# A change to a kernel

A Trainium2 kernel in Tile. Each change is traced through the code before it is run; then its result is given, and at the end why.

## The inputs

The reference program's inputs, by name, type and shape:

~~~text
L0_attn_a_x: float32 [8, 256, 128]
L0_attn_a_w_q: float32 [128, 64]
L0_attn_a_w_k: float32 [128, 64]
L0_attn_a_w_v1: float32 [128, 64]
L0_attn_a_w_v2: float32 [64, 128]
L0_attn_b_W_theta: float32 [32, 128]
L0_attn_b_W_phi: float32 [32, 128]
L0_attn_b_W_g: float32 [128, 128]
L0_ffn_router_w: float32 [8, 128]
L0_ffn_router_b: float32 [8]
L0_ffn_w1: float32 [8, 128, 512]
L0_ffn_b1: float32 [8, 512]
L0_ffn_w2: float32 [8, 512, 128]
L0_ffn_b2: float32 [8, 128]
L0_ffn_gamma: float32 [128]
L0_ffn_beta: float32 [128]
L1_attn_a_q_w: float32 [128, 128]
L1_attn_a_q_b: float32 [128]
L1_attn_a_k_w: float32 [128, 128]
L1_attn_a_k_b: float32 [128]
L1_attn_a_v_w: float32 [128, 256]
L1_attn_a_v_b: float32 [256]
L1_attn_a_g_w: float32 [128, 256]
L1_attn_a_g_b: float32 [256]
L1_attn_a_o_w: float32 [256, 128]
L1_attn_a_o_b: float32 [128]
L1_attn_b_Wq: float32 [128, 128]
L1_attn_b_Aq: float32 [128, 8]
L1_attn_b_Bq: float32 [8, 128]
L1_attn_b_Wk: float32 [128, 128]
L1_attn_b_Ak: float32 [128, 8]
L1_attn_b_Bk: float32 [8, 128]
L1_attn_b_Wv: float32 [128, 128]
L1_attn_b_Av: float32 [128, 8]
L1_attn_b_Bv: float32 [8, 128]
L1_attn_b_Wo: float32 [128, 128]
L1_attn_b_bo: float32 [128]
L1_ffn_w_gate: int32 [384, 128]
L1_ffn_w_up: int32 [384, 128]
L1_ffn_w_down: int32 [128, 384]
~~~

## The kernel

This version passes the check below. Parts that the changes do not touch are left out, as marked.

~~~python
from collections import deque
from contextlib import ExitStack
import numpy as np
import concourse.bass as bass
import concourse.tile as tile
from concourse import mybir
from concourse.masks import make_identity
from concourse._compat import with_exitstack
F32 = mybir.dt.float32
I32 = mybir.dt.int32
AF = mybir.ActivationFunctionType
ALU = mybir.AluOpType
AX = mybir.AxisListType
P = 128
B, S, D = 8, 256, 128
GROUPS = 4
NT = 4
N = NT * P
HEADS = 16
KDIM = 8
VDIM = 16
VONE = VDIM + 1
ONES = VDIM
HV = HEADS * VONE
WORK = 576
EPS = 1e-5
MASKED = -1e30
PE, ACT, DVE, POOL, SP = "pe", "act", "dve", "pool", "sp"
HANDOFF = {PE: 0.3, ACT: 0.2, DVE: 0.2, POOL: 0.25, SP: 2.3}
TABLE_LOAD = 1.3
class Thread:
    def __init__(self, steps, rank, t, last):
        self.steps, self.rank, self.t, self.last = steps, rank, t, last
        self.done, self.joiners = False, []
    def after(self, engine=None):
        return self.t + (HANDOFF[self.last] if self.last not in (None, engine) else 0.0)
class Store:
    def __init__(self, items, strict):
        self.items = [(0.0, n, item) for n, item in enumerate(items)]
        self.waiting, self.strict = [], strict
    def next(self):
        times = sorted(i[0] for i in self.items)
        best = None
        asked = sorted((w for w in self.waiting), key=lambda w: (w[0].rank, w[1]))
        for w in asked:
            if len(times) >= w[2]:
# ... lines 47 to 55 left out
class Plan:
    def __init__(self):
        self.free = {e: 0.0 for e in (PE, ACT, DVE, POOL, SP)}
        self.steps = {e: [] for e in self.free}
        self.stores, self.untils, self.sleeping = [], [], []
        self.table = None
        self.current = None
        self.count = 0
        self.now = 0.0
    def store(self, items, strict=False):
        s = Store(items, strict)
        self.stores.append(s)
        return s
    def spawn(self, steps, rank=None):
        c = self.current
        th = Thread(steps, c.rank if rank is None else rank, c.t if c else 0.0, c.last if c else None)
        self.resume(th, None)
        return th
    def start(self, steps, rank, us):
        def later():
            yield wake(us)
            yield from steps
        self.spawn(later(), rank)
    def put(self, store, *items):
        for item in items:
            self.count += 1
            store.items.append((self.current.after(), self.count, item))
    def resume(self, th, value):
        outer, self.current = self.current, th
# ... lines 85 to 92 left out
        self.current = outer
# ... lines 94 to 98 left out
        elif kind == "get":
            want[1].waiting.append((th, self.count, want[2]))
        elif kind == "join":
            th.join = want[1]
# ... lines 103 to 109 left out
    def joined(self, th):
        if th.join and all(j.done for j in th.join):
            th.t, th.last = max([th.after()] + [j.after() for j in th.join]), None
            th.join = None
            th.ready_to_go = True
            self.go.append(th)
    def run(self):
        self.go = []
        while True:
# ... lines 119 to 121 left out
            if fired:
# ... lines 123 to 125 left out
                self.resume(u[0], None)
                continue
            best = None
            if self.sleeping:
                best = (min(self.sleeping)[0], None, None)
            for e, queue in self.steps.items():
                if queue:
                    start = max(self.free[e], min(q[0] for q in queue))
                    if best is None or start < best[0]:
                        best = (start, e, None)
            for s in self.stores:
                found = s.next()
                if found and (best is None or found[0] < best[0]):
                    best = (found[0], None, s)
            if best is None:
                break
            start, e, s = best
            self.now = max(self.now, start)
            if e is None and s is None:
                nap = min(self.sleeping)
                self.sleeping.remove(nap)
                nap[2].t, nap[2].last = max(nap[2].t, start), None
                self.resume(nap[2], None)
                continue
            if s is not None:
                s.items.sort(key=lambda i: i[:2])
                w = s.next()[1]
                s.waiting.remove(w)
                got = [s.items.pop(0)[2] for _ in range(w[2])]
                w[0].t, w[0].last = start, None
                self.resume(w[0], got[0] if w[2] == 1 else got)
                continue
            able = [q for q in self.steps[e] if q[0] <= start]
            q = min(able, key=lambda q: (q[4] not in (None, self.table), q[1].rank, q[2]))
            _, th, _, us, table = q
            for queue in self.steps.values():
                queue[:] = [r for r in queue if r[1] is not th]
            if table not in (None, self.table):
                us += TABLE_LOAD
                self.table = table
# ... lines 166 to 168 left out
        stuck = [s.waiting for s in self.stores if s.waiting] + self.untils
        assert not stuck, f"the plan is stuck at {self.now}: {stuck}"
def step(engine, us, table=None):
    return ("step", ((engine, us, table),))
def either(*choices):
    return ("step", tuple((e, us, None) for e, us in choices))
def get(store, n=1):
    return ("get", store, n)
def join(threads):
    return ("join", list(threads))
def until(condition):
    return ("until", condition)
def wake(us):
    return ("at", us)
@with_exitstack
def hybrid(ctx: ExitStack, tc: tile.TileContext, t: dict, out: bass.AP):
    nc = tc.nc
    plan = Plan()
    put, spawn = plan.put, plan.spawn
    const = ctx.enter_context(tc.tile_pool(name="const", bufs=1))
    psum = ctx.enter_context(tc.tile_pool(name="psum", bufs=1, space=bass.MemoryType.PSUM))
    def buffer(name, shape, dtype=F32):
        return const.tile(shape, dtype, tag=name, name=name)
    def buffers(name, n, shape):
        return plan.store([buffer(f"{name}{i}", shape) for i in range(n)])
    def load(name, shape, src=None, dtype=F32):
        tl = buffer(f"c_{name}", shape, dtype)
        nc.sync.dma_start(tl, t[name] if src is None else src)
        plan.free[SP] += 0.5
        return tl
    def load_row(name, n):
        tl = buffer(f"c_{name}", [P, n])
        nc.scalar.dma_start(tl, t[name].partition_broadcast(P))
        return tl
# ... lines 203 to 205 left out
    for g in range(GROUPS):
        x.append(buffer(f"x{g}", [P, NT, D]))
    nc.sync.dma_start(x[0], x_in[0])
    a_t = load("a_t", [64, 3, P])
# ... lines 210 to 218 left out
    w_ret_vg = load("r_vg", [P, 512])
    own_head = load("r_own", [P, HEADS, VONE])
    w_ret_o = load("r_o", [P, 2, D], t["r_o"].rearrange("(c p) d -> p c d", p=P))
    wi_gate = load("g_gate", [P, 384], dtype=I32)
# ... lines 223 to 234 left out
    nc.scalar.dma_start(b_ret_qk, t["r_qkb"])
    b_ret_vg = load_row("r_vgb", 512)
    b_ret_o = load_row("r_ob", D)
    b_lora_o = load_row("l_ob", D)
    ident = buffer("ident", [P, P])
    make_identity(nc, ident)
    minus_half = buffer("mhalf", [P, NT])
    nc.gpsimd.memset(minus_half, -0.5)
    causal_add = buffer("causal_add", [P, 3, P])
    nc.gpsimd.memset(causal_add, 0.0)
    for c in (0, 2):
        nc.gpsimd.affine_select(
            out=causal_add[:, c, :], in_=causal_add[:, c, :], compare_op=ALU.is_ge,
            fill=MASKED, base=0, pattern=[[-1, P]], channel_multiplier=1,
        )
    causal_add = causal_add.rearrange("p a b -> p (a b)")
    plan.free[POOL], plan.free[ACT] = 4.5, 8.0
    banks = [psum.tile([P, N], F32, tag=f"bank{i}", name=f"bank{i}") for i in range(4)]
    twins = [psum.tile([P, 2, N], F32, tag=f"twin{i}", name=f"twin{i}") for i in range(2)]
    of_twins = [tw[:, k, :] for tw in twins for k in range(2)]
    bank = plan.store(banks + of_twins, strict=True)
    first_twin, second_twin = plan.store([]), plan.store([])
    work = buffers("work", 31, [P, WORK])
    small = buffers("small", 16, [P, P])
    probs = buffers("probs", 6, [P, 2, N])
    wide = buffers("wide", 4, [P, 2, N])
    r_spread = buffers("r_spread", 2, [P, 4, 2, S])
    l_spread = buffers("l_spread", 2, [P, 4, 2, S])
    r_values = buffers("r_values", 3, [P, 2, HV + KDIM * 2])
    l_values = buffers("l_values", 3, [P, 2, HV + KDIM * 2])
    chunk_mul = buffer("chunk_mul", [P, 64])
    made = {}
    def view(buf, pattern, n=N, **sizes):
        return buf[:, :n].rearrange(pattern, **sizes)
    def flat(tl):
        return tl.rearrange("p a b -> p (a b)")
    def tokens(row, n):
        return row.unsqueeze(1).to_broadcast([P, n, row.shape[1]])
    def spread_over(a, n):
        return a.unsqueeze(2).to_broadcast([P, a.shape[1], n])
    def copied(dst, src, us):
        e = yield either((ACT, us), (DVE, us + 0.1))
        (nc.scalar.copy if e == ACT else nc.vector.tensor_copy)(dst, src)
    def constants():
        yield step(POOL, 1.2)
        for e in range(2):
            half = slice(64 * e, 64 * e + 64)
            nc.gpsimd.memset(chunk_mul[half, :], 1.0)
            nc.gpsimd.affine_select(
                out=chunk_mul[half, :], in_=chunk_mul[half, :], compare_op=ALU.is_ge,
                fill=0.0, base=0, pattern=[[1, 64]], channel_multiplier=-1,
            )
        for store in (r_values, r_spread, l_values, l_spread):
            for _, _, tl in list(store.items):
                if tl.shape[1] == 2:
                    yield step(POOL, 0.6)
                    nc.gpsimd.memset(tl, 1.0)
                else:
                    for c in range(2):
                        yield step(POOL, 0.95)
                        nc.gpsimd.memset(tl[:, :, c, :], float(c))
        made["constants"] = True
    def causal_weights():
        w = buffer("a_w", [P, 2, P])
        ps = yield get(bank)
        yield step(PE, 0.5)
        nc.tensor.matmul(ps[:, :P], a_t[:, 0, :], a_t[:, 1, :], start=True, stop=True)
        nc.tensor.matmul(ps[:, P : 2 * P], a_t[:, 2, :], a_v2, start=True, stop=True)
        yield step(DVE, 0.6)
        nc.vector.tensor_scalar_mul(w[:, 0, :], ps[:, :P], 0.125)
        nc.vector.tensor_copy(w[:, 1, :], ps[:, P : 2 * P])
        put(bank, ps)
        made["causal"] = w
    def linear_weights():
        w = buffer("b_w", [P, P])
        ps = yield get(bank)
        yield step(PE, 0.3)
        nc.tensor.matmul(ps[:, :P], b_tp[:, 1, :], b_tp[:, 0, :], start=True, stop=True)
        yield step(DVE, 0.3)
        nc.vector.tensor_scalar_mul(w, ps[:, :P], float(D**-0.5))
        put(bank, ps)
        made["linear"] = w
    def retention_weights():
        for w in (w_ret_vg, b_ret_vg):
            yield step(DVE, 0.9)
            v = w[:, : HEADS * VDIM].rearrange("p (h d) -> p h d", h=HEADS)
            mean = buffer("r_mean", [P, HEADS]) if w is w_ret_vg else buffer("r_mean_b", [P, HEADS])
            nc.vector.tensor_reduce(mean, v, AX.X, ALU.add)
            nc.vector.scalar_tensor_tensor(
                v, spread_over(mean, VDIM), -1.0 / VDIM, v, ALU.mult, ALU.add
            )
        made["retention"] = True
    def silu_weights():
        ws = []
        for wi in (wi_gate, wi_up, wi_down):
            w = wi.bitcast(F32)
            yield step(DVE, 0.75)
            nc.vector.tensor_copy(w, wi)
            nc.vector.tensor_scalar_mul(w, w, float(np.float32(1.0 / 127.0)))
            ws.append(w)
        made["silu"] = ws
    def softmax_weights():
        w = w_lora
        ps = yield get(bank)
# ... lines 339 to 351 left out
    def layernorm(src, y):
        s = yield get(small)
        stats = view(s, "p (t c) -> p t c", 24, t=NT)
        mv = s[:, 24:32].rearrange("p (t c) -> p t c", t=NT)
# ... lines 356 to 364 left out
        nc.gpsimd.tensor_tensor(shift, shift, rstd, ALU.mult)
        def half(tiles):
            for i in tiles:
                e = yield either((ACT, 0.32), (DVE, 0.4))
                if e == ACT:
# ... lines 370 to 372 left out
                    )
                else:
                    nc.vector.tensor_scalar(
                        y[:, i, :], src[:, i, :], mv[:, i, 0:1], rstd[:, i : i + 1],
                        ALU.subtract, ALU.mult,
                    )
        yield join([spawn(half(range(2 * k, 2 * k + 2))) for k in range(2)])
        put(small, s)
    def transposed(y):
        yT = yield get(work)
        ps = yield get(bank)
        yield step(PE, 0.46)
        for i in range(NT):
            nc.tensor.transpose(ps[:, i * P : (i + 1) * P], y[:, i, :], ident)
        yield from copied(yT[:, :N], ps, 0.6)
        put(bank, ps)
        return yT
    def normalised(g, keep=False):
        y = yield get(work)
        y4 = view(y, "p (t d) -> p t d", t=NT)
        yield from layernorm(x[g], y4)
        yT = yield from transposed(y4)
        if keep:
            return y, y4, yT
        put(work, y)
        return yT
    def add_row_to(g, row):
        yield step(POOL, 1.27)
        nc.gpsimd.tensor_tensor(x[g], x[g], tokens(row, NT), ALU.add)
    def add_to(g, tiles, ps):
        xs = flat(x[g][:, tiles, :])
        yield step(DVE, 0.16 + 0.135 * (tiles.stop - tiles.start))
        nc.vector.tensor_tensor(xs, ps, xs, ALU.add)
    def by_tiles(ps, w, yT, tiles=range(NT)):
        for n, i in enumerate(tiles):
            nc.tensor.matmul(
                ps[:, n * D : (n + 1) * D], yT[:, i * P : (i + 1) * P], w, start=True, stop=True
            )
# ... lines 411 to 414 left out
        def queries():
            ps = yield get(bank)
            yield step(PE, 0.86)
            nc.tensor.matmul(ps, w[:, 0, :], yT[:, :N], start=True, stop=True)
            yield from copied(q[:, :N], ps, 0.6)
            put(bank, ps)
        def value():
            ps = yield get(bank)
            yield step(PE, 0.86)
            by_tiles(ps, w[:, 1, :], yT)
            yield from copied(values[:, :N], ps, 0.6)
            put(bank, ps)
        def sequence(b):
            at = b * S
            v = view(values, "p (t d) -> p t d", t=NT)
            blocks = ((0, 0, P), (P, P, 3 * P))
            p = yield get(work)
            pT = yield get(work)
            s = yield get(small)
            nmax, sums = s[:, 0:2], s[:, 2:4]
            ps = yield get(bank)
            yield step(PE, 0.65)
            for q0, lo, hi in blocks:
                nc.tensor.matmul(
                    ps[:, lo:hi], q[:, at + q0 : at + q0 + P], yT[:, at : at + hi - lo],
                    start=True, stop=True,
                )
            yield step(DVE, 0.56)
            nc.vector.tensor_tensor(p[:, : 3 * P], ps[:, : 3 * P], causal_add, ALU.add)
            put(bank, ps)
            yield step(DVE, 0.69)
            for i, (q0, lo, hi) in enumerate(blocks):
                nc.vector.tensor_reduce(nmax[:, i : i + 1], p[:, lo:hi], AX.X, ALU.max, negate=True)
            yield step(ACT, 1.3, "exp")
            for i, (q0, lo, hi) in enumerate(blocks):
                nc.scalar.activation(
                    p[:, lo:hi], p[:, lo:hi], AF.Exp, bias=nmax[:, i : i + 1],
                    accum_out=sums[:, i : i + 1],
                )
            ps = yield get(bank)
            yield step(PE, 0.34)
            for i in range(3):
                nc.tensor.transpose(ps[:, i * P : (i + 1) * P], p[:, i * P : (i + 1) * P], ident)
            yield from copied(pT[:, : 3 * P], ps[:, : 3 * P], 0.48)
            put(bank, ps)
            put(work, p)
            yield step(DVE, 0.17)
            nc.vector.reciprocal(sums, sums)
            ps = yield get(bank)
            yield step(PE, 0.65)
            nc.tensor.matmul(ps[:, :P], pT[:, :P], v[:, 2 * b, :], start=True, stop=True)
            nc.tensor.matmul(ps[:, P:S], pT[:, P : 2 * P], v[:, 2 * b, :], start=True, stop=False)
            nc.tensor.matmul(
                ps[:, P:S], pT[:, 2 * P : 3 * P], v[:, 2 * b + 1, :], start=False, stop=True
            )
            put(work, pT)
            yield step(DVE, 0.7)
            for i in range(2):
                xs = x[g][:, 2 * b + i, :]
                nc.vector.scalar_tensor_tensor(
                    xs, ps[:, i * P : (i + 1) * P], sums[:, i : i + 1], xs, ALU.mult, ALU.add
                )
            put(bank, ps)
            put(small, s)
# ... lines 479 to 482 left out
        yield join([spawn(sequence(b)) for b in range(2)])
# ... lines 484 to 505 left out
        ps = yield get(bank)
# ... lines 507 to 515 left out
    def ffn_relu(g):
        y, y4, yT = yield from normalised(g, keep=True)
        h = [None] * 4
        def biases():
            yield step(POOL, 1.27)
            nc.gpsimd.tensor_tensor(y4, y4, tokens(b2, NT), ALU.add)
            yield from add_row_to(g, beta)
        def up(c):
            h[c] = yield get(work)
            ps = yield get(bank)
            yield step(PE, 0.86)
            nc.tensor.matmul(ps, w1[:, c * P : (c + 1) * P], yT[:, :N], start=True, stop=True)
            e = yield either((ACT, 0.69), (DVE, 0.75))
            if e == ACT:
                nc.scalar.activation(h[c][:, :N], ps, AF.Relu, bias=b1[:, c : c + 1])
            else:
                nc.vector.tensor_scalar(h[c][:, :N], ps, b1[:, c : c + 1], 0.0, ALU.add, ALU.max)
            put(bank, ps)
# ... lines 534 to 547 left out
        yield join([spawn(up(c)) for c in range(4)] + [adding])
        put(work, yT)
        yield join([spawn(down(range(2 * k, 2 * k + 2))) for k in range(2)])
        put(work, *h)
        yield from layernorm(y4, y4)
# ... lines 553 to 556 left out
        put(work, y)
    def spread_heads(qk, b, spread):
        for i in range(4):
            yield step(SP, 0.5)
            nc.sync.dma_start(
                spread[32 * i : 32 * i + KDIM], qk[32 * i : 32 * i + 32, :, b * S : (b + 1) * S]
            )
    def newton_root(r, a, t):
        nc.vector.tensor_scalar(
            t.bitcast(I32), a.bitcast(I32), 1, None, ALU.logical_shift_right
        )
        nc.vector.tensor_scalar(
            r.bitcast(I32), t.bitcast(I32), -1.0, float(0x5F3759DF), ALU.mult, ALU.add
        )
        for _ in range(3):
            nc.vector.tensor_tensor(t, r, r, ALU.mult)
            nc.vector.scalar_tensor_tensor(t, t, -0.5, a, ALU.mult, ALU.mult)
            nc.vector.scalar_tensor_tensor(r, t, 1.5, r, ALU.add, ALU.mult)
    def retention(g):
        yT = yield from normalised(g)
        yield until(lambda: "retention" in made and "constants" in made)
        adding = spawn(add_row_to(g, b_ret_o))
        def rotated(i):
            part2 = yield get(work)
            a = qk[:, i, :], part2[:, :N]
            ps = yield get(bank, 2)
            def part(k):
                n = 2 * i + k
                yield step(PE, 0.86)
                nc.tensor.matmul(ps[k], w_ret_qk[:, n, :], yT[:, :N], start=True, stop=True)
                yield step(DVE, 0.75)
                nc.vector.scalar_tensor_tensor(
                    a[k].rearrange("p (b s) -> p b s", b=2), ps[k].rearrange("p (b s) -> p b s", b=2),
                    b_ret_qk[:, n : n + 1], tokens(rot_tab[:, n, :], 2), ALU.add, ALU.mult,
                )
                put(bank, ps[k])
            yield join([spawn(part(k)) for k in range(2)])
            e = yield either((POOL, 1.27), (DVE, 0.7))
            (nc.gpsimd if e == POOL else nc.vector).tensor_tensor(a[0], a[0], a[1], ALU.add)
            put(work, part2)
        def values_and_gate(b):
            v = yield get(r_values)
            gate = yield get(work)
            def part(m):
                ps = yield get(bank)
                yield step(PE, 0.86)
                at = b * S + m * P
                nc.tensor.matmul(ps, yT[:, at : at + P], w_ret_vg, start=True, stop=True)
                yield step(DVE, 0.42)
                nc.vector.tensor_tensor(
                    v[:, m, :HV].rearrange("p (h d) -> p h d", h=HEADS)[:, :, :VDIM],
                    ps[:, :256].rearrange("p (h d) -> p h d", h=HEADS),
                    b_ret_vg[:, :256].rearrange("p (h d) -> p h d", h=HEADS), ALU.add,
                )
                yield step(DVE, 0.42)
                nc.vector.tensor_tensor(
                    gate[:, m * 256 : (m + 1) * 256], ps[:, 256:], b_ret_vg[:, 256:], ALU.add
                )
                put(bank, ps)
            yield join([spawn(part(m)) for m in range(2)])
            yield step(ACT, 0.62, "silu")
            nc.scalar.activation(gate[:, :N], gate[:, :N], AF.Silu)
            return v, gate
        def scores(b, s):
            spread = yield get(r_spread)
            yield from spread_heads(qk, b, spread)
            def masked(i, ps):
                yield step(DVE, 0.69)
                nc.vector.tensor_tensor(
                    view(s[i], "p (n q) -> p n q", q=64), ps.rearrange("p (n q) -> p n q", q=64),
                    tokens(chunk_mul, 8), ALU.mult,
                )
                put(bank, ps)
            children = []
            for i2 in range(2):
                ps = yield get(bank, 2)
                yield step(PE, 0.95)
                for jt in range(8):
                    for e in range(2):
                        for n in range(2):
                            rows = slice(32 * (2 * i2 + n), 32 * (2 * i2 + n) + 32)
                            at = (jt % 2) * P + 64 * e
                            nc.tensor.matmul(
                                ps[n][64 * e : 64 * e + 64, 64 * jt : 64 * jt + 64],
                                spread[rows, jt // 2, 1, at : at + 64],
                                spread[rows, jt // 2, 0, at : at + 64], start=True, stop=True,
                            )
                children += [spawn(masked(2 * i2 + n, ps[n])) for n in range(2)]
            put(r_spread, spread)
            yield join(children)
        def states(b, v, state):
            kT = yield get(work)
            ps = yield get(bank)
            yield step(PE, 0.24)
            for m in range(2):
                at = b * S + m * P
                nc.tensor.transpose(ps[:, m * P : (m + 1) * P], qk[:, 1, at : at + P], ident)
            yield from copied(kT[:, : 2 * P], ps[:, : 2 * P], 0.37)
            put(bank, ps)
            def own(n, ps):
                yield step(DVE, 0.44)
                nc.vector.tensor_tensor(
                    view(state[n], "p (h d) -> p h d", HV, h=HEADS),
                    ps[:, :HV].rearrange("p (h d) -> p h d", h=HEADS), own_head, ALU.mult,
                )
                put(bank, ps)
            children = []
            for chunks in ((0, 1), (2,)):
                ps = yield get(bank, len(chunks))
                ps = ps if len(chunks) > 1 else [ps]
                yield step(PE, 0.5)
                for n, to in zip(chunks, ps):
                    m, rows = n // 2, slice(64 * (n % 2), 64 * (n % 2) + 64)
                    nc.tensor.matmul(
                        to[:, :HV], kT[rows, m * P : (m + 1) * P], v[rows, m, :HV],
                        start=True, stop=True,
                    )
                children += [spawn(own(n, to)) for n, to in zip(chunks, ps)]
            yield join(children)
            put(work, kT)
            for n in range(1, 3):
                yield step(POOL, 0.75)
                nc.gpsimd.tensor_tensor(
                    state[n][:, :HV], state[n][:, :HV], state[n - 1][:, :HV], ALU.add
                )
        def weighted(b, m, s, v, state, o, sq):
            ps = yield get(bank)
            yield step(PE, 0.5)
            for e in range(2):
                if m + e > 0:
                    at = b * S + m * P + 64 * e
                    nc.tensor.matmul(
                        ps[64 * e : 64 * e + 64, :HV], qk[:, 0, at : at + 64],
                        state[2 * m + e - 1][:, :HV], start=True, stop=False,
                    )
            for h0 in range(0, HEADS, 4):
                yield step(PE, 0.66)
                for h in range(h0, h0 + 4):
                    for e in range(2):
                        half = slice(64 * e, 64 * e + 64)
                        alone = m + e == 0
                        at = 64 * (h // 4 * 2 + m)
                        nc.tensor.matmul(
                            ps[half, VONE * h : VONE * (h + 1)], s[h % 4][half, at : at + 64],
                            v[half, m, VONE * h : VONE * (h + 1)], start=alone,
                            stop=alone or h == HEADS - 1,
                        )
            yield from copied(o[:, m * HV : (m + 1) * HV], ps[:, :HV], 0.39)
            yield step(ACT, 0.4)
            nc.scalar.activation(sq[:, m * HV : (m + 1) * HV], ps[:, :HV], AF.Square)
            put(bank, ps)
        def finished(b, o, sq, gate):
            st = yield get(small)
            of, sf = (view(a, "p (h d) -> p h d", 2 * HV, d=VONE) for a in (o, sq))
            den, var, root, tmp = (st[:, 32 * n : 32 * n + 32] for n in range(4))
            yield step(DVE, 1.15)
            nc.vector.tensor_scalar(
                den, sf[:, :, VDIM], 1.0, float(VDIM * EPS), ALU.max, ALU.mult
            )
            nc.vector.tensor_reduce(var, sf[:, :, :VDIM], AX.X, ALU.add)
            nc.vector.tensor_tensor(var, var, den, ALU.add)
            put(work, sq)
            yield step(DVE, 2.2)
            newton_root(root, var, tmp)
            y = yield get(work)
            yield step(DVE, 0.7)
            nc.vector.scalar_tensor_tensor(
                view(y, "p (h d) -> p h d", d=VDIM), of[:, :, :VDIM], float(VDIM**0.5),
                spread_over(root, VDIM), ALU.mult, ALU.mult,
            )
            put(work, o)
            put(small, st)
            yield step(POOL, 1.27)
            nc.gpsimd.tensor_tensor(y[:, :N], y[:, :N], gate[:, :N], ALU.mult)
            put(work, gate)
            oT = yield get(work)
            ps = yield get(bank)
            yield step(PE, 0.46)
            for c in range(2):
                for m in range(2):
                    nc.tensor.transpose(
                        ps[:, c * S + m * P : c * S + (m + 1) * P],
                        y[:, m * 256 + c * P : m * 256 + (c + 1) * P], ident,
                    )
            put(work, y)
            yield from copied(oT[:, :N], ps, 0.6)
            put(bank, ps)
            ps = yield get(bank)
            yield step(PE, 0.86)
            for m in range(2):
                for c in range(2):
                    nc.tensor.matmul(
                        ps[:, m * D : (m + 1) * D],
                        oT[:, c * S + m * P : c * S + (m + 1) * P], w_ret_o[:, c, :],
                        start=(c == 0), stop=(c == 1),
                    )
            put(work, oT)
            yield from add_to(g, slice(2 * b, 2 * b + 2), ps[:, : 2 * D])
            put(bank, ps)
        def sequence(b):
            v, gate = yield from values_and_gate(b)
            s = yield get(work, 4)
            state = yield get(work, 3)
            yield join([spawn(scores(b, s)), spawn(states(b, v, state))])
            o = yield get(work)
            sq = yield get(work)
            yield join([spawn(weighted(b, m, s, v, state, o, sq)) for m in range(2)])
            put(work, *s, *state)
            put(r_values, v)
            yield from finished(b, o, sq, gate)
        qk = yield get(wide)
        yield join([spawn(rotated(i)) for i in range(2)])
        yield join([spawn(sequence(b)) for b in range(2)] + [adding])
        put(work, yT)
        put(wide, qk)
    def ffn_silu(g):
        yT = yield from normalised(g)
        yield until(lambda: "silu" in made)
        w_gate, w_up, w_down = made["silu"]
        h = [None] * 3
        def up(c):
            cols = slice(c * P, (c + 1) * P)
            h[c] = yield get(work)
            ps = yield get(bank, 2)
            def second():
                yield step(PE, 0.86)
                nc.tensor.matmul(ps[1], w_up[:, cols], yT[:, :N], start=True, stop=True)
            yield step(PE, 0.86)
            nc.tensor.matmul(ps[0], w_gate[:, cols], yT[:, :N], start=True, stop=True)
            child = spawn(second())
            yield step(ACT, 0.6, "silu")
            nc.scalar.activation(h[c][:, :N], ps[0], AF.Silu)
            put(bank, ps[0])
            yield join([child])
            yield step(DVE, 0.7)
            nc.vector.tensor_tensor(h[c][:, :N], ps[1], h[c][:, :N], ALU.mult)
            put(bank, ps[1])
        def down(tiles):
            ps = yield get(bank)
            for n, i in enumerate(tiles):
                yield step(PE, 0.66)
                for c in range(3):
                    nc.tensor.matmul(
                        ps[:, n * D : (n + 1) * D], h[c][:, i * P : (i + 1) * P], w_down[:, c, :],
                        start=(c == 0), stop=(c == 2),
                    )
            yield from add_to(g, slice(tiles.start, tiles.stop), ps[:, : 2 * D])
            put(bank, ps)
        yield join([spawn(up(c)) for c in range(3)])
        put(work, yT)
        yield join([spawn(down(range(2 * k, 2 * k + 2))) for k in range(2)])
        put(work, *h)
    class Sequence:
        pass
    firsts, seconds = deque(), deque()
    todo = {"sequences": 2 * GROUPS, "groups": GROUPS}
    def place(h):
        return slice(32 * (h % 4), 32 * (h % 4) + 32), h // 4
    def pairs_of_scores():
        yield until(lambda: firsts)
        halves = yield get(bank, 8)
        put(bank, *[b for b in halves if not any(b is h for h in of_twins)])
        put(first_twin, twins[0])
        put(second_twin, twins[1])
        while todo["sequences"]:
            yield until(lambda: firsts or seconds or not todo["sequences"])
            if not (firsts or seconds):
                break
            one = firsts.popleft() if firsts else None
            two = None
            if seconds:
                n = 0
                if one and len(seconds) > 1 and seconds[0][1] // 2 == seconds[1][1] // 2:
                    n = int(seconds[0][1] % 2 == one[1] % 2)
                two = seconds[n]
                del seconds[n]
            plan.current.rank = min(a[0].g for a in (one, two) if a)
            if one:
                ps1 = yield get(first_twin)
            if two:
                ps2 = yield get(second_twin)
            yield step(PE, 0.9)
            for n in range(2):
                for k in range(2):
                    if one:
                        seq, h2 = one
                        rows, j = place(2 * h2 + k)
                        nc.tensor.matmul(
                            ps1[:, k, n * S : (n + 1) * S],
                            seq.spread[rows, j, 0, n * P : (n + 1) * P],
                            seq.spread[rows, j, 1, :], start=True, stop=True,
                        )
                    if two:
                        seq, h2 = two
                        rows, j = place(2 * h2 + k)
                        nc.tensor.matmul(
                            ps2[:, k, n * S : (n + 1) * S],
                            seq.spread[rows, j, 1, n * P : (n + 1) * P],
                            seq.spread[rows, j, 0, :], start=True, stop=True,
                        )
            if one:
                spawn(maxima(*one, ps1), rank=one[0].g)
            if two:
                two[0].scored += 1
                if two[0].scored == HEADS // 2:
                    put(l_spread, two[0].spread)
                spawn(exponentials(*two, ps2), rank=two[0].g)
        put(bank, *of_twins)
    def maxima(seq, h2, ps):
        half = h2 // 4
        if h2 % 4 == 0:
            seq.nmax[half] = yield get(small)
        nmax = seq.nmax[half][:, :16].rearrange("p (j i m) -> p j i m", i=4, j=2)
        yield step(DVE, 1.23)
        nc.vector.tensor_reduce(
            nmax[:, h2 % 4 // 2, 2 * (h2 % 2) : 2 * (h2 % 2) + 2, :],
            ps.rearrange("p k (m s) -> p k m s", m=2), AX.X, ALU.max, negate=True,
        )
        put(first_twin, ps)
        if h2 % 4 < 3:
            return
        rows = yield get(small)
        ps = yield get(bank)
        yield step(PE, 0.12)
        nc.tensor.transpose(ps[:16, :P], seq.nmax[half][:, :16], ident)
        put(small, seq.nmax[half])
        yield from copied(rows[:16, :], ps[:16, :P], 0.25)
        put(bank, ps)
        for j in range(2):
            yield step(SP, 0.5)
            nc.sync.dma_start(
                seq.spread[KDIM:P:32, 2 * half + j, 0, :], rows[8 * j : 8 * j + 8, :]
            )
        put(small, rows)
        yield wake(plan.current.after())
        seconds.extend((seq, 4 * half + n) for n in range(4))
        if half == 0:
            seq.parts = []
        seq.parts.append(spawn(weighted(seq, half)))
    def exponentials(seq, h2, ps):
        p = yield get(probs)
        yield step(ACT, 1.05, "exp")
        nc.scalar.activation(flat(p), flat(ps), AF.Exp)
        put(second_twin, ps)
        seq.p[h2] = (p, plan.current.after())
    def weighted(seq, half):
        yield until(lambda: all(4 * half + n in seq.p for n in range(4)))
        o = yield get(bank)
        for n in range(2):
            pair = [4 * half + 2 * n + k for k in range(2)]
            plan.current.t = max([plan.current.t] + [seq.p[h2][1] for h2 in pair])
            yield step(PE, 0.9)
            for c in range(2):
                for k in range(2):
                    for h2 in pair:
                        h = 2 * h2 + k
                        i, j = h % 4, h // 4
                        nc.tensor.matmul(
                            o[32 * i : 32 * (i + 1), (j % 2) * S : (j % 2 + 1) * S],
                            seq.v[:, c, VONE * h : VONE * h + 32],
                            seq.p[h2][0][:, k, c * S : (c + 1) * S], start=(c == 0), stop=(c == 1),
                        )
            put(probs, *[seq.p[h2][0] for h2 in pair])
        oT = yield get(work)
        yield from copied(oT[:, :N], o, 0.6)
        put(bank, o)
        ps = yield get(bank)
        yield step(PE, 0.46)
        for m in range(2):
            for j in range(2):
                nc.tensor.transpose(
                    ps[:, (2 * m + j) * P : (2 * m + j + 1) * P],
                    oT[:, j * S + m * P : j * S + (m + 1) * P], ident,
                )
        put(work, oT)
        rsum = yield get(small)
        yield step(DVE, 0.56)
        of = ps.rearrange("p (h c) -> p h c", c=32)
        nc.vector.reciprocal(rsum[:, :16], of[:, :, ONES])
        nc.vector.tensor_tensor(
            view(seq.y, "p (m h d) -> p m h d", 2 * D, m=2, d=KDIM)[
                :, :, 8 * half : 8 * half + 8, :
            ],
            of[:, :, :KDIM].rearrange("p (m h) d -> p m h d", m=2),
            spread_over(rsum[:, :16], KDIM).rearrange("p (m h) d -> p m h d", m=2), ALU.mult,
        )
        put(bank, ps)
        put(small, rsum)
    def softmax_attention(g):
        yT = yield from normalised(g)
        yield until(lambda: "softmax" in made and "constants" in made)
        w = made["softmax"]
        adding = spawn(add_row_to(g, b_lora_o))
        def projected(i):
            ps = yield get(bank)
            yield step(PE, 0.86)
            nc.tensor.matmul(ps, w[:, i, :], yT[:, :N], start=True, stop=True)
            yield from copied(qk[:, i, :], ps, 0.6)
            put(bank, ps)
        def sequence(b):
            seq = Sequence()
            seq.g, seq.nmax, seq.p, seq.scored, seq.parts = g, {}, {}, 0, []
            seq.spread = yield get(l_spread)
            yield step(SP, 0.5)
            nc.sync.dma_start(
                seq.spread[KDIM:P:32, :, 0, :], seq.spread[KDIM + 1 : P : 32, :, 0, :]
            )
            yield from spread_heads(qk, b, seq.spread)
            landed = plan.current.after()
            seq.v = yield get(l_values)
            ps = yield get(bank)
            yield step(PE, 0.45)
            by_tiles(ps, w[:, 2, :], yT, range(2 * b, 2 * b + 2))
            yield step(ACT, 0.4)
            for m in range(2):
                nc.scalar.copy(
                    seq.v[:, m, :HV].rearrange("p (h d) -> p h d", d=VONE)[:, :, :KDIM],
                    ps[:, m * D : (m + 1) * D].rearrange("p (h d) -> p h d", d=KDIM),
                )
            put(bank, ps)
            seq.y = yield get(work)
            yield wake(max(landed, plan.current.after()))
            firsts.extend((seq, h2) for h2 in range(HEADS // 2))
            yield until(lambda: len(seq.parts) == 2)
            yield join(seq.parts)
            todo["sequences"] -= 1
            put(l_values, seq.v)
            oT = yield get(work)
            ps = yield get(bank)
            yield step(PE, 0.24)
            for m in range(2):
                nc.tensor.transpose(
                    ps[:, m * P : (m + 1) * P], seq.y[:, m * D : (m + 1) * D], ident
                )
            put(work, seq.y)
            yield from copied(oT[:, :S], ps[:, :S], 0.37)
            put(bank, ps)
            ps = yield get(bank)
            yield step(PE, 0.45)
            by_tiles(ps, w_lora_o, oT, range(2))
            put(work, oT)
            yield from add_to(g, slice(2 * b, 2 * b + 2), ps[:, : 2 * D])
            put(bank, ps)
        qk = yield get(wide)
        yield join([spawn(projected(i)) for i in range(2)])
        yield join([spawn(sequence(b)) for b in range(2)] + [adding])
        put(work, yT)
        put(wide, qk)
    def layers(g):
        yield from causal_attention(g)
        yield from ffn_relu(g)
        yield from linear_attention(g)
        yield from ffn_relu(g)
        yield from retention(g)
        yield from ffn_silu(g)
        yield from softmax_attention(g)
        yield from ffn_silu(g)
        for k in range(2):
            yield step(SP, 0.5)
            nc.sync.dma_start(x_out[g][:, 2 * k : 2 * k + 2, :], x[g][:, 2 * k : 2 * k + 2, :])
    LAST = GROUPS
    plan.start(causal_weights(), LAST, 5.0)
    for g in range(GROUPS):
        plan.start(layers(g), g, 4.0 + 1.5 * g)
    plan.start(constants(), LAST, 8.0)
    plan.start(linear_weights(), LAST, 16.0)
    plan.start(retention_weights(), LAST, 22.0)
    plan.start(silu_weights(), LAST, 24.0)
    plan.start(softmax_weights(), LAST, 24.0)
    plan.start(pairs_of_scores(), 0, 0.0)
    plan.run()
    return plan
def _retention_tables():
    idx = np.arange(S, dtype=np.float32)
    half = (1.0 / np.power(10000.0, np.linspace(0.0, 1.0, KDIM // 2))).astype(np.float32)
    angle = (idx[None, :] * np.repeat(half, 2)[:, None]).astype(np.float64)
    sign = np.where(np.arange(KDIM) % 2 == 0, -1.0, 1.0)[:, None]
    cos, sin = np.cos(angle), np.sin(angle) * sign
    m = np.arange(S, dtype=np.float64)
    tab = np.empty((HEADS, KDIM, 4, S))
    for h in range(HEADS):
        log_decay = np.log1p(-(2.0 ** (-5.0 - h)))
        norm = np.sqrt(np.cumsum(np.exp(m * log_decay)))
# ... lines 1040 to 1044 left out
def _by_head_rows():
    i, r, j = np.meshgrid(np.arange(4), np.arange(KDIM), np.arange(4), indexing="ij")
    return (KDIM * (4 * j + i) + r).reshape(P)
def _layout(i):
    def swapped(a):
        return a.reshape(*a.shape[:-1], -1, 2)[..., ::-1].reshape(a.shape)
    q, qb, k, kb = (i[f"L1_attn_a_{n}"] for n in ("q_w", "q_b", "k_w", "k_b"))
    rows = _by_head_rows()
    q, qs, k, ks = (a[..., rows] for a in (q, swapped(q), k, swapped(k)))
    qb, qbs, kb, kbs = (a[rows] for a in (qb, swapped(qb), kb, swapped(kb)))
    lora = {"q": rows, "k": rows, "v": np.arange(D)}
    own = np.repeat(rows[:, None] // KDIM == np.arange(HEADS), VONE, 1)
    return {
        "x": i["L0_attn_a_x"].reshape(B * S, D),
# ... lines 1059 to 1071 left out
        "r_vg": np.concatenate([i["L1_attn_a_v_w"], i["L1_attn_a_g_w"]], 1),
        "r_own": own.reshape(P, HEADS, VONE).astype(np.float32),
        "r_vgb": np.concatenate([i["L1_attn_a_v_b"], i["L1_attn_a_g_b"]]),
        "r_o": i["L1_attn_a_o_w"],
# ... lines 1076 to 1085 left out
def kernel(**inputs):
# ... lines 1087 to 1090 left out
    for name, a in _layout({k: np.asarray(v) for k, v in inputs.items()}).items():
        a = np.ascontiguousarray(a)
        arrays[f"in_{name}"] = a
        t[name] = nc.dram_tensor(
            f"in_{name}", a.shape, mybir.dt.from_np(a.dtype), kind="ExternalInput"
        ).ap()
    out = nc.dram_tensor("out", (B, S, D), F32, kind="ExternalOutput").ap()
# ... lines 1098 to 1102 left out
~~~

## The check

Each version is built for the chip and then run in the instruction-level simulator with its race detector on. The run must end, and the outputs must be finite and agree with the reference within bounds. A version can fail by a data race, a semaphore race, a deadlock, NaN or inf, wrong values, a read of memory that it has not written, or a refusal by the build. The simulator fills memory that was never written with NaN and refuses most reads of bytes that still belong to an earlier tile. Tile gives a tile its slot at its first write; tiles of one tag take their slots in the order in which the code first writes them, while other ready work may be reordered; a deadlock over slots is found when the kernel is built.

## Change 1, to the kernel above

~~~diff
--- before.py
+++ after.py
@@ -253,11 +253,11 @@
     twins = [psum.tile([P, 2, N], F32, tag=f"twin{i}", name=f"twin{i}") for i in range(2)]
     of_twins = [tw[:, k, :] for tw in twins for k in range(2)]
     bank = plan.store(banks + of_twins, strict=True)
-    first_twin, second_twin = plan.store([]), plan.store([])
-    work = buffers("work", 31, [P, WORK])
+    twin = plan.store([])
+    work = buffers("work", 29, [P, WORK])
     small = buffers("small", 16, [P, P])
     probs = buffers("probs", 6, [P, 2, N])
-    wide = buffers("wide", 4, [P, 2, N])
+    wide = buffers("wide", 5, [P, 2, N])
     r_spread = buffers("r_spread", 2, [P, 4, 2, S])
     l_spread = buffers("l_spread", 2, [P, 4, 2, S])
     r_values = buffers("r_values", 3, [P, 2, HV + KDIM * 2])
@@ -679,9 +679,30 @@
                 nc.gpsimd.tensor_tensor(
                     state[n][:, :HV], state[n][:, :HV], state[n - 1][:, :HV], ALU.add
                 )
-        def weighted(b, m, s, v, state, o, sq):
-            ps = yield get(bank)
-            yield step(PE, 0.5)
+        def within(s, v, of):
+            ps = yield get(bank, 2)
+            for m in range(2):
+                yield step(PE, 0.8)
+                for j in range(4):
+                    for i in range(4):
+                        for e in range(2):
+                            half = slice(64 * e, 64 * e + 64)
+                            at, h = 64 * (2 * j + m), 4 * j + i
+                            nc.tensor.matmul(
+                                ps[e][32 * i : 32 * i + 32, 64 * (4 * m + j) : 64 * (4 * m + j + 1)],
+                                v[half, m, VONE * h : VONE * h + 32], s[i][half, at : at + 64],
+                                start=True, stop=True,
+                            )
+            def kept(e):
+                yield from copied(
+                    of.rearrange("p m (j e q) -> p (m j) e q", j=4, e=2)[:, :, e, :],
+                    ps[e].rearrange("p (n q) -> p n q", q=64), 0.62,
+                )
+                put(bank, ps[e])
+            yield join([spawn(kept(e)) for e in range(2)])
+        def weighted(b, m, of, state, o, sq):
+            ps = yield get(bank)
+            yield step(PE, 1.0)
             for e in range(2):
                 if m + e > 0:
                     at = b * S + m * P + 64 * e
@@ -689,18 +710,14 @@
                         ps[64 * e : 64 * e + 64, :HV], qk[:, 0, at : at + 64],
                         state[2 * m + e - 1][:, :HV], start=True, stop=False,
                     )
-            for h0 in range(0, HEADS, 4):
-                yield step(PE, 0.66)
-                for h in range(h0, h0 + 4):
-                    for e in range(2):
-                        half = slice(64 * e, 64 * e + 64)
-                        alone = m + e == 0
-                        at = 64 * (h // 4 * 2 + m)
-                        nc.tensor.matmul(
-                            ps[half, VONE * h : VONE * (h + 1)], s[h % 4][half, at : at + 64],
-                            v[half, m, VONE * h : VONE * (h + 1)], start=alone,
-                            stop=alone or h == HEADS - 1,
-                        )
+            turn = ident.rearrange("p (i c) -> p i c", i=4)[:, :, :VONE]
+            for j in range(4):
+                for e in range(2):
+                    nc.tensor.matmul(
+                        ps[64 * e : 64 * e + 64, 4 * VONE * j : 4 * VONE * (j + 1)],
+                        of[:, m, P * j + 64 * e : P * j + 64 * e + 64], turn,
+                        start=(m + e == 0), stop=(m + e == 0 or j == 3),
+                    )
             yield from copied(o[:, m * HV : (m + 1) * HV], ps[:, :HV], 0.39)
             yield step(ACT, 0.4)
             nc.scalar.activation(sq[:, m * HV : (m + 1) * HV], ps[:, :HV], AF.Square)
@@ -757,12 +774,17 @@
             v, gate = yield from values_and_gate(b)
             s = yield get(work, 4)
             state = yield get(work, 3)
-            yield join([spawn(scores(b, s)), spawn(states(b, v, state))])
+            summing = spawn(states(b, v, state))
+            yield join([spawn(scores(b, s)), summing])
+            of = yield get(wide)
+            yield from within(s, v, of)
+            put(work, *s)
+            put(r_values, v)
             o = yield get(work)
             sq = yield get(work)
-            yield join([spawn(weighted(b, m, s, v, state, o, sq)) for m in range(2)])
-            put(work, *s, *state)
-            put(r_values, v)
+            yield join([spawn(weighted(b, m, of, state, o, sq)) for m in range(2)])
+            put(work, *state)
+            put(wide, of)
             yield from finished(b, o, sq, gate)
         qk = yield get(wide)
         yield join([spawn(rotated(i)) for i in range(2)])
@@ -816,70 +838,61 @@
         yield until(lambda: firsts)
         halves = yield get(bank, 8)
         put(bank, *[b for b in halves if not any(b is h for h in of_twins)])
-        put(first_twin, twins[0])
-        put(second_twin, twins[1])
+        put(twin, *twins)
         while todo["sequences"]:
             yield until(lambda: firsts or seconds or not todo["sequences"])
-            if not (firsts or seconds):
+            chosen = []
+            for queue, of_keys in ((firsts, 0), (seconds, 1), (firsts, 0), (seconds, 1)):
+                for n in range(min(2, len(queue))):
+                    if len(chosen) == 2 or any(h2 % 2 == queue[n][1] % 2 for _, _, h2 in chosen):
+                        continue
+                    if n and queue[0][1] // 2 != queue[1][1] // 2:
+                        continue
+                    chosen.append((of_keys, *queue[n]))
+                    del queue[n]
+                    break
+            if not chosen:
                 break
-            one = firsts.popleft() if firsts else None
-            two = None
-            if seconds:
-                n = 0
-                if one and len(seconds) > 1 and seconds[0][1] // 2 == seconds[1][1] // 2:
-                    n = int(seconds[0][1] % 2 == one[1] % 2)
-                two = seconds[n]
-                del seconds[n]
-            plan.current.rank = min(a[0].g for a in (one, two) if a)
-            if one:
-                ps1 = yield get(first_twin)
-            if two:
-                ps2 = yield get(second_twin)
+            plan.current.rank = min(seq.g for _, seq, _ in chosen)
+            ps = yield get(twin, len(chosen))
+            ps = ps if len(chosen) > 1 else [ps]
             yield step(PE, 0.9)
             for n in range(2):
                 for k in range(2):
-                    if one:
-                        seq, h2 = one
+                    for (of_keys, seq, h2), to in zip(chosen, ps):
                         rows, j = place(2 * h2 + k)
                         nc.tensor.matmul(
-                            ps1[:, k, n * S : (n + 1) * S],
-                            seq.spread[rows, j, 0, n * P : (n + 1) * P],
-                            seq.spread[rows, j, 1, :], start=True, stop=True,
+                            to[:, k, n * S : (n + 1) * S],
+                            seq.spread[rows, j, of_keys, n * P : (n + 1) * P],
+                            seq.spread[rows, j, 1 - of_keys, :], start=True, stop=True,
                         )
-                    if two:
-                        seq, h2 = two
-                        rows, j = place(2 * h2 + k)
-                        nc.tensor.matmul(
-                            ps2[:, k, n * S : (n + 1) * S],
-                            seq.spread[rows, j, 1, n * P : (n + 1) * P],
-                            seq.spread[rows, j, 0, :], start=True, stop=True,
-                        )
-            if one:
-                spawn(maxima(*one, ps1), rank=one[0].g)
-            if two:
-                two[0].scored += 1
-                if two[0].scored == HEADS // 2:
-                    put(l_spread, two[0].spread)
-                spawn(exponentials(*two, ps2), rank=two[0].g)
+            for (of_keys, seq, h2), to in zip(chosen, ps):
+                if of_keys:
+                    seq.scored += 1
+                    if seq.scored == HEADS // 2:
+                        put(l_spread, seq.spread)
+                spawn((exponentials if of_keys else maxima)(seq, h2, to), rank=seq.g)
         put(bank, *of_twins)
     def maxima(seq, h2, ps):
         half = h2 // 4
-        if h2 % 4 == 0:
-            seq.nmax[half] = yield get(small)
-        nmax = seq.nmax[half][:, :16].rearrange("p (j i m) -> p j i m", i=4, j=2)
+        flat_nmax = seq.nmax[:, 16 * half : 16 * half + 16]
+        nmax = flat_nmax.rearrange("p (j i m) -> p j i m", i=4, j=2)
         yield step(DVE, 1.23)
         nc.vector.tensor_reduce(
             nmax[:, h2 % 4 // 2, 2 * (h2 % 2) : 2 * (h2 % 2) + 2, :],
             ps.rearrange("p k (m s) -> p k m s", m=2), AX.X, ALU.max, negate=True,
         )
-        put(first_twin, ps)
-        if h2 % 4 < 3:
+        put(twin, ps)
+        seq.found[half] += 1
+        if seq.found[half] < 4:
             return
         rows = yield get(small)
         ps = yield get(bank)
         yield step(PE, 0.12)
-        nc.tensor.transpose(ps[:16, :P], seq.nmax[half][:, :16], ident)
-        put(small, seq.nmax[half])
+        nc.tensor.transpose(ps[:16, :P], flat_nmax, ident)
+        seq.turned += 1
+        if seq.turned == 2:
+            put(small, seq.nmax)
         yield from copied(rows[:16, :], ps[:16, :P], 0.25)
         put(bank, ps)
         for j in range(2):
@@ -890,14 +903,12 @@
         put(small, rows)
         yield wake(plan.current.after())
         seconds.extend((seq, 4 * half + n) for n in range(4))
-        if half == 0:
-            seq.parts = []
         seq.parts.append(spawn(weighted(seq, half)))
     def exponentials(seq, h2, ps):
         p = yield get(probs)
         yield step(ACT, 1.05, "exp")
         nc.scalar.activation(flat(p), flat(ps), AF.Exp)
-        put(second_twin, ps)
+        put(twin, ps)
         seq.p[h2] = (p, plan.current.after())
     def weighted(seq, half):
         yield until(lambda: all(4 * half + n in seq.p for n in range(4)))
@@ -955,7 +966,8 @@
             put(bank, ps)
         def sequence(b):
             seq = Sequence()
-            seq.g, seq.nmax, seq.p, seq.scored, seq.parts = g, {}, {}, 0, []
+            seq.g, seq.found, seq.p, seq.parts = g, [0, 0], {}, []
+            seq.turned, seq.scored = 0, 0
             seq.spread = yield get(l_spread)
             yield step(SP, 0.5)
             nc.sync.dma_start(
@@ -975,6 +987,7 @@
                 )
             put(bank, ps)
             seq.y = yield get(work)
+            seq.nmax = yield get(small)
             yield wake(max(landed, plan.current.after()))
             firsts.extend((seq, h2) for h2 in range(HEADS // 2))
             yield until(lambda: len(seq.parts) == 2)
~~~

### Trace

1. The diff by hunk.
   - Stores: `first_twin` and `second_twin` become one `twin`; `work` goes 31 to 29; `wide` goes 4 to 5.
   - Retention: new `within` (two banks, `v`, `s`, a `wide` tile `of`); `weighted` takes `of` and multiplies by `turn`, a view of `ident`.
   - Retention `sequence`: `states` is spawned first, `s` and `v` are returned after `within`, and `of` is taken and returned.
   - `pairs_of_scores`: one or two entries of opposite `h2` parity, from either queue.
   - `maxima`: one `seq.nmax` per sequence, with counters `found` and `turned`.
   - `exponentials` returns to `twin`; the softmax `sequence` creates the new fields.

2. Space. `work` loses 2·576·4 = 4608 bytes per partition and `wide` gains 2·512·4 = 4096. Use falls by 512 bytes. PSUM keeps four banks and two twins of two banks each, eight in all.

3. Operands of `within`. `v[half, m, VONE * h : VONE * h + 32]` at h=0 is columns 0..31, at h=7 119..150, at h=15 255..286. The tile has 272+16 = 288 columns. Is anything beyond 271 unwritten? `values_and_gate` writes only 16 of every 17 columns below 272, but `nc.gpsimd.memset(tl, 1.0)` over both r_values chunks comes first, and `retention` waits for `"constants" in made`. So columns 272..286 and every head's 17th column hold 1.0, finite. The `s[i]` columns `64 * (2 * j + m)` run 0, 64, ..., 448; `masked` wrote all 512.

4. Orientation. `scores` has keys stationary and queries moving, so `s` rows are keys and columns are queries, block jt = 2j+m, buffer i = h%4. In `within` the stationary operand is v (64 keys × 32) and the moving one is s (64 keys × 64 queries), giving 32 value columns × 64 queries at partitions 32i. Head h=4j+i matches buffer i and block 2j+m.

5. PSUM banks in `within`. Row tiles are 64e and column tiles 32i. The Trainium skill's PSUM page says that different row tiles must not write one bank together. Could e=0 and e=1 meet? The target is `ps[e]`, and the two banks come from `get(bank, 2)`, so each row half has its own bank. The four i values go to different quadrants. Each matmul has `start=True` on its own 64 columns and nothing accumulates later, so clearing the bank's bits does no harm. Columns `64 * (4 * m + j)` cover 0..511 for m=0,1 and j=0..3; with four i values, all 128 partitions are filled.

6. Evacuation. `of` is [128,2,512]; `(j e q)` has strides 128, 64, 1, and m has stride 512 = 4·128, so `(m j)` merges into eight steps of 128. Slice e gives [128,8,64] with index n=4m+j, the PSUM order. The two copies write disjoint bytes of `of` and are joined before `weighted`, so all 1024 columns of `of` are written.

7. `turn` in `weighted`. `ident` viewed as (4,32) and cut to 17 gives columns 32i+c, c<17. The product over 128 partitions is out[q, 17i+c] = of[32i+c, q], at columns 68j..68j+67, that is 17·(4j+i)+c. For j=3 it ends at 272. Rows 17..31 of each block meet only zeros of the identity and are finite by step 3.

8. Accumulation. For m=0, e=0 there is no state matmul: four `start=True` writes land on disjoint columns of quadrants 0 and 1. For m=0, e=1 the state matmul starts all 272 columns on quadrants 2 and 3, then four `start=False` writes add, with stop at j=3. The e=0 starts clear only quadrants 0 and 1, since the zero region is bank × written quadrants. For m=1 both halves begin with state. Both kinds contract all 128 rows, so no two row tiles share this bank.

9. Does the moving operand's [128,4,17] shape fit the [64,68] output? Both have 68 columns per row, below 512, and the strides lie within partitions. Whether the builder requires equal rank is not visible, and the Trainium skill does not say. It remains a residual risk, not a finding.

10. Returns in retention. `put(work, *s)` and `put(r_values, v)` follow `within`; `states` was joined earlier and the new `weighted` names neither. `of` returns after both `weighted` threads. Can `wide` lock? Each of four groups can hold one `qk`, which leaves a fifth tile. Its holder needs only work and bank before returning it. `linear_attention` is left out, so its use is unseen. `s` is now freed before `o` and `sq` are asked for, easing the cut to 29. The exact plan depends on times and the left-out `next`; no stuck cycle appears.

11. Pairing. Even h2 uses rows 0..63, odd h2 rows 64..127, by `place(2 * h2 + k)`. With queue h2=0..7 the first turn takes 0 from `firsts`; with `seconds` empty, the third pass rejects 0's parity where equal and takes 1. Each chosen entry has its own twin, and k selects the bank and the row tile, so row tiles never share a bank. `del queue[n]` is followed by `break`. A non-empty queue always gives a choice at n=0, so `if not chosen` is reached only when `todo` is zero.

12. Could both twins sit in `exponentials` waiting on six `probs`? Entries arrive in fours and leave almost in order, swapping only inside a pair. With one group of four complete and two of the next, the older group's `weighted` can run: it needs only a bank, and no bank holder needs a twin. It returns two probs, then two more, so the waiters proceed.

13. `seq.nmax`. Is it taken before use? `seq.nmax = yield get(small)` precedes `firsts.extend`. Half 0 uses columns 0..15, half 1 columns 16..31. Each of four h2 values fills four columns, so sixteen are written when `found[half]` reaches 4, whatever the order. `turned` reaches 2 only after the second transpose is emitted, then the buffer is returned. The removed `if half == 0: seq.parts = []` is covered by `[]` in `sequence`, which also makes half 1 finishing first safe.

14. The maxima DMA into row 8 of `seq.spread` touches only j=2·half and 2·half+1. All four first-pass scores of that half precede it in code, and the seconds are queued after it. Tile orders both. `scored` counts to 8 before `l_spread` is returned.

15. Weighing. No fault is established. The riskiest new access is the pair of row halves in `within` writing PSUM, closed by `ps[e][32 * i : 32 * i + 32, ...]` with separate banks. What remains open is the plan's stuck assertion with 29 work buffers and the rank of `turn`. The forecast is that it passes.

Verdict before the run: it passes the check (chance of passing: 80 in 100).

### Result

The version passed the check.

## Why change 1 passed

A near version produced NaN or inf:

~~~text
NonfiniteError: dt.float32@twin0_142_set:[[1024, 128], [1, 1024]]_acted has 94 nonfinite elements, 0.07171630859375%
~~~

From that version to this one:

~~~diff
--- before.py
+++ after.py
@@ -891,5 +891,6 @@
         yield step(PE, 0.12)
         nc.tensor.transpose(ps[:16, :P], flat_nmax, ident)
-        if sum(seq.found) == 8:
+        seq.turned += 1
+        if seq.turned == 2:
             put(small, seq.nmax)
         yield from copied(rows[:16, :], ps[:16, :P], 0.25)
@@ -966,5 +967,6 @@
         def sequence(b):
             seq = Sequence()
-            seq.g, seq.found, seq.p, seq.scored, seq.parts = g, [0, 0], {}, 0, []
+            seq.g, seq.found, seq.p, seq.parts = g, [0, 0], {}, []
+            seq.turned, seq.scored = 0, 0
             seq.spread = yield get(l_spread)
             yield step(SP, 0.5)
~~~

The easiest place to break was the lifetime of `seq.nmax`, now one `small` buffer for both halves of a sequence. Each half's `maxima` raises `found` early, then yields for `rows`, a bank and the PE before its `nc.tensor.transpose(ps[:16, :P], flat_nmax, ident)`.

The near version returned the buffer on `if sum(seq.found) == 8:`. If both counts reach 4 before the first half resumes, that half sees 8 and returns the buffer while the other half's transpose is still unissued. The other half then sees 8 too and returns it again. A new holder of `small` may write those 16 columns first, or two holders may share the buffer.

The message fits: `twin0` exponentiated by `AF.Exp` has 94 nonfinite elements of 131072. Overwritten maxima would be sent by DMA into `seq.spread` as the shift, so the exponent can overflow. That path is likely; the message names no pair of accesses.

This version counts `seq.turned += 1` after each transpose is emitted, with no yield between, so the value 2 occurs once and after both reads. The rule, a buffer goes back once and after its last reader is issued, comes from the code's `Store`. Tile orders accesses as the code emits them, so an early or double return is seen as legal reuse. The chip was not run.

The trace in hindsight. Step 13 decided it: `turned` reaches 2 "only after the second transpose is emitted", which is exactly what the near version lacked. It did not spell out that both halves can be suspended between `found` and the transpose. Step 15 instead named the row halves in `within` as the riskiest access.



The result settles the doubts of steps 9 and 10: the builder accepts the `[128,4,17]` `turn` operand, and the plan with 29 `work` and 5 `wide` buffers does not get stuck. Steps 9 and 10 rested in part on unseen builder rules, `next` and `linear_attention`. Bank separation in step 5 is read from the code, where each row half writes its own bank `ps[e]`; nothing shown says that the simulator checks for two row tiles in one bank, and the chip was not run.

To carry over. When two coroutines come to share one pooled buffer, check that its return counts or joins readers already issued, rather than writers finished before further yields.
